# A change to a kernel

A Trainium2 kernel in Tile for eight cores. Each change is traced through the code before it is run; then its result is given, and at the end why.

## The inputs

From the reference program:

~~~python
kernel_name = 'mk_macaron_d1_jaxref_r8_930874'
~~~

The reference program's inputs, by name, type and shape, before any split over the cores:

~~~text
L0_attn_x: bfloat16 [32, 256, 128]
L0_attn_W_qkv: bfloat16 [128, 384]
L0_attn_W_out: bfloat16 [128, 128]
L0_ffn_router_w: bfloat16 [8, 128]
L0_ffn_w1: bfloat16 [128, 1536]
L0_ffn_w2: bfloat16 [1536, 128]
~~~

## The kernel

This version passes the check below.

~~~python
import numpy as np
import concourse.bass as bass
from concourse import mybir
F16 = mybir.dt.float16
BF = mybir.dt.bfloat16
F32 = mybir.dt.float32
ALU = mybir.AluOpType
AF = mybir.ActivationFunctionType
NB = 4
T = 256
WIDTHS = [128] * 4 + [256] * 4
CHUNK_EXPERT = [e for e in range(8) for _ in range(WIDTHS[e] // 128)]
NCH = len(CHUNK_EXPERT)
SUM_SCALE = 1.0 / T
H_SCALE = 0.5
Y_SCALE = 0.5 / H_SCALE ** 2
ORDER = """
    Y100 R10 H100 H101 H100 H101 xT H100 H102 xT H105 H102 H101 setup H105 R10 R10 H102 H103 setup R10 R10 H104 R10
    H103 R10 R10 R10 R10 H105 H104 R11 H103 H113 R10 H114 R10 H113 R11 H104 R10 W H114 W R10 R10 H112 R11 R10 R11 R10
    H110 H112 H114 W R11 W R10 R10 W H110 R10 R11 H125 R10 R11 R10 R11 H112 H132 H125 T1011 R11 T1000 H113 H132 T1010
    T1000 R11 H111 T1100 R11 H123 T1010 R11 H111 T1000 T1001 R11 H123 H110 H132 H111 T1010 R11 R11 T1011 T1001 H125
    H115 R11 H123 T1011 T1001 R11 T1100 H115 T1011 T1101 T1100 T1110 R11 H121 R11 F100 R11 T1110 H124 H121 H115 AT0
    Y110 T1100 R11 H124 AT0 T1110 AT0 H120 R11 H121 AT0 H124 H133 H120 AT0 AT0 H133 T1111 AT0 H122 T1211 T1111 H134
    H122 AT0 T1101 H120 H134 T1210 AT0 H130 T1101 T1200 H133 H135 AT0 H130 H122 T1101 AT0 H135 T1111 AT0 T1200 T1210
    F110 H131 H135 T1210 AT0 AT1 T1201 H130 H131 AT0 T1211 H134 AT1 T1301 AT0 AT0 AT1 Y120 T1201 T1200 AT1 T1210 H131
    AT0 AT1 AT1 T1211 T1201 AT1 AT0 AT0 T1211 AT0 T1311 AT0 AT1 T1300 F120 AT1 AT0 T1300 AT2 Y130 AT0 T1301 AT2 AT1
    AT0 T1300 AT1 T1301 AT1 AT2 T1311 AT0 AT2 AT1 T1310 AT2 T1311 AT0 AT1 T1310 AT2 W AT0 W AT1 AT1 H200 AT2 H203 H200
    R20 AT1 R20 AT2 T1310 H203 AT2 H200 H205 R20 AT1 H203 H205 H202 R20 AT1 AT1 T1301 H202 R20 H205 H201 R20 AT2 T1311
    AT1 R20 H201 H204 F130 R20 AT1 H204 H202 AT2 Y200 AT2 W W R20 AT2 W AT1 AT3 R20 W AT2 AT1 W H204 W R20 AT3 AT2 W W
    AT1 R20 R20 AT2 AT3 R20 AT1 R20 H201 AT3 W R20 R20 W AT1 R20 AT2 AT3 AT3 R20 H212 R20 AT3 H214 T2010 T2010 H212
    H214 R21 R21 AT3 T2010 AT2 T2000 H214 T2000 R21 H213 R21 AT3 R21 H215 R21 R21 R21 T2000 AT2 AT2 T2011 T2011 H215
    H213 T2000 T2011 AT3 T2010 H212 T2001 AT3 R21 AT3 AT2 H211 AT3 R21 AT2 T2001 H213 H211 H210 W R21 AT2 AT3 T2001
    H211 R21 R21 T2011 AT2 H215 R21 AT3 W AT3 W R21 W AT2 W W F200 R21 R21 H210 R21 AT2 AT3 F200 Y210 R21 AT2 AT3 H210
    R21 AT3 H225 AT3 R22 AT3 R22 H220 H225 T2110 T2100 R22 R22 R22 T2110 H220 R22 T2100 H224 H225 T2110 AT3 R22 R22
    H223 H220 R22 T2100 AT3 H224 T2110 R22 H223 T2101 T2101 R22 AT3 H222 H223 R22 R22 H221 T2101 AT3 H224 W W R22 H222
    H221 AT3 T2101 R22 AT3 T2111 H221 R22 R22 R22 H233 R22 R22 H232 T2111 H233 R23 H222 R23 T2210 H232 H231 H233 R23
    T2111 R23 T2210 H232 H231 H234 T2211 R23 H234 R23 H231 H235 F210 R23 T2201 T2211 R23 T2200 R23 Y220 H235 H230
    T2200 T2201 R23 F210 H230 H235 R23 H234 T2200 R23 R23 H230 T2210 T2201 R23 R23 T2310 R23 R23 T2311 T2310 T2201 R23
    T2311 T2211 R23 R23 T2300 T2310 F220 T2301 T2311 F220 T2300 Y231 T2310 T2301 T2311 T2300 W W T2301 W W F231 W Y230
    T2300 T2301 F230 F230 F231
""".split()
POOL_SQUARES = """
    H100 H102 H104 H105 H110 H114 H115 H122 H124 H125 H131 H135 H200 H201 H202 H204 H205 H210 H212 H213 H215 H221 H222
    H224 H225 H232 H235
""".split()
ACT_HALVES = """
    T1011 T1100 T1101 T1210 T1211 T1301 T1311 T2000 T2010 T2011 T2101 T2110 T2201
""".split()
DVE_COPIES = """
    AT0.6 AT0.8 AT1.6 AT2.26 AT2.6 AT2.8 AT3.20 F120.0 F231.0 H100.1 H101.1 H105.1 H114.1 H115.1 H120.1 H124.1 H201.1
    H214.1 H215.1 H222.1 H224.1
""".split()
def input_shard_spec():
    return {"L0_attn_x": (("core_a", "core_b", "hbm"), None, None)}
def _bf16(a):
    import ml_dtypes
    return np.asarray(a, np.float32).astype(ml_dtypes.bfloat16)
def _const_bf():
    ident = np.eye(128)
    center = np.eye(128) - 1.0 / 128
    ones = np.full((128, 2), 1.0 / 128)
    return _bf16(np.concatenate([ident, center, ones], 1))
def _const_f16():
    ident = np.eye(128, dtype=np.float32)
    inv = 1.0 / 500000.0 ** (np.arange(0, 8, 2, dtype=np.float32) / 8)
    t = 2 * np.arange(128)[:, None] + np.arange(2)[None, :]
    ang = t.astype(np.float32)[:, :, None] * inv[None, None, :]
    ang = np.tile(np.concatenate([ang, ang], -1), (1, 1, 16))
    cos, sin = np.cos(ang), np.sin(ang) * np.tile(np.repeat([-1.0, 1.0], 4), 16)
    sc = 8 ** -0.5
    cs = np.concatenate([cos * sc, cos, sin * sc, sin], -1).reshape(128, 1024)
    c = np.arange(128)
    blk = (c[:, None] // 8 == c[None, :] // 8) * SUM_SCALE
    return np.concatenate([ident, ident / Y_SCALE, cs, blk, blk], 1).astype(np.float16)
def kernel(tc, ins, outs):
    nc = tc.nc
    x, out = ins["L0_attn_x"], outs[0]
    with (
        tc.sbuf_pool(name="const", bufs=1) as cp,
        tc.sbuf_pool(name="work", bufs=1) as wp,
        tc.sbuf_pool(name="keep", bufs=1) as kp,
        tc.psum_pool(name="ph", bufs=2) as ph,
        tc.psum_pool(name="pt", bufs=2) as pt,
        tc.psum_pool(name="pm", bufs=1) as pm,
    ):
        nc.scalar.preload_act_table_set("natural_log_exp_and_others")
        w1 = cp.tile([128, 1536], BF, name="w1")
        nc.scalar.dma_start(out=w1[:, 0:512], in_=ins["L0_ffn_w1"][:, 0:512])
        nc.scalar.dma_start(out=w1[:, 512:1536], in_=ins["L0_ffn_w1"][:, 512:1536])
        cb = cp.tile([128, 258], BF, name="cb")
        nc.sync.dma_start(out=cb[:], in_=nc.inline_tensor(_const_bf(), name="ctab_bf")[:, :])
        identb, center, onesb = cb[:, 0:128], cb[:, 128:256], cb[:, 256:257]
        x_sb = kp.tile([128, NB, 2, 128], BF, name="x_sb")
        xv = x[:, :, :].rearrange("b (p n) d -> p b n d", n=2)
        nc.sync.dma_start(out=x_sb[:, 0:2], in_=xv[:, 0:2])
        rw = cp.tile([8, 128], BF, name="rw")
        nc.sync.dma_start(out=rw[:], in_=ins["L0_ffn_router_w"][:, :])
        const = cp.tile([128, 1536], F16, name="const")
        cdram = nc.inline_tensor(_const_f16(), name="ctab")
        nc.sync.dma_start(out=const[:, 0:256], in_=cdram[:, 0:256])
        nc.sync.dma_start(out=x_sb[:, 2:4], in_=xv[:, 2:4])
        ident, identy = const[:, 0:128], const[:, 128:256]
        cs = const[:, 256:1280].rearrange("p (n c) -> p n c", n=2)
        kvmask = const[:, 1280:1536]
        w2 = cp.tile([128, NCH, 128], BF, name="w2")
        nc.scalar.dma_start(out=w2[:], in_=ins["L0_ffn_w2"].rearrange("(c p) d -> p c d", p=128))
        wqkv = cp.tile([128, 384], BF, name="wqkv")
        nc.sync.dma_start(out=wqkv[:], in_=ins["L0_attn_W_qkv"][:, :])
        nc.sync.dma_start(out=const[:, 256:1536], in_=cdram[:, 256:1536])
        wout = cp.tile([128, 128], BF, name="wout")
        nc.sync.dma_start(out=wout[:], in_=ins["L0_attn_W_out"][:, :])
        eps = cp.tile([128, 1], F32, name="eps")
        nc.gpsimd.memset(eps[:], 1e-5)
        zero = cp.tile([128, 512], BF, name="zero")
        nc.vector.memset(zero[:], 0.0)
        warm = pt.tile([128, 512], F32, name="warm", tag="ye")
        for i in range(7):
            nc.tensor.matmul(warm[:], lhsT=zero[:, 0:128], rhs=zero[:], start=True, stop=True)
        xT0 = kp.tile([128, 2, 4, 128], F16, name="xT0")
        w1c = cp.tile([128, 1536], F16, name="w1c")
        def transpose_x(grp):
            tp = pm.tile([128, 4, 128], BF, name=f"tp{grp}", tag="m0")
            for n in range(4):
                nc.tensor.transpose(tp[:, n], x_sb[:, 2 * grp + n // 2, n % 2], identb)
            yield
            nc.vector.tensor_copy(xT0[:, grp], tp[:])
            yield
        def center_w1(k, eng):
            wps = ph.tile([128, 512], F32, name=f"wps{k}", tag="h") if k < 2 else pt.tile([128, 512], F32, name=f"wps{k}", tag="ye")
            nc.tensor.matmul(wps[:], lhsT=center, rhs=w1[:, k * 512:(k + 1) * 512], start=True, stop=True)
            dst = w1c[:, k * 512:(k + 1) * 512]
            if eng is nc.scalar:
                nc.scalar.activation(dst, wps[:], AF.Copy, scale=H_SCALE)
            else:
                eng.tensor_scalar(dst, wps[:], H_SCALE, None, ALU.mult)
        list(transpose_x(0))
        center_w1(0, nc.scalar)
        center_w1(1, nc.vector)
        center_w1(2, nc.scalar)
        def router_weights():
            rst = wp.tile([8, 6], F32, name="rst")
            rmv = wp.tile([8, 2], F32, name="rmv")
            nc.vector.bn_stats(rst[:], rw[:])
            nc.vector.bn_aggr(rmv[:], rst[:])
            rwc = wp.tile([8, 128], F32, name="rwc")
            nc.vector.tensor_scalar(rwc[:], rw[:], rmv[:, 0:1], None, ALU.subtract)
            rwh = wp.tile([8, 2, 128], F16, name="rwh")
            nc.vector.tensor_copy(rwh[:, 0], rwc[:])
            nc.vector.tensor_tensor(rwh[:, 1], rwc[:], rwh[:, 0], ALU.subtract)
            rwt_ps = pm.tile([128, 2, 8], F16, name="rwt_ps", tag="m0")
            for i in range(2):
                nc.tensor.transpose(rwt_ps[:, i], rwh[:, i], ident[0:8, 0:8])
            nc.vector.tensor_copy(rwt[:], rwt_ps[:])
        wall = cp.tile([128, 384], F16, name="wall")
        qkv = [kp.tile([128, 2, 512], F16, name=f"qkv{b}") for b in range(NB)]
        for b in range(NB):
            nc.gpsimd.memset(qkv[b][:, :, 384:512], 1.0)
        def setup_attn():
            wps = pm.tile([128, 384], F32, name="wqps", tag="m0")
            nc.tensor.matmul(wps[:], lhsT=center, rhs=wqkv[:], start=True, stop=True)
            yield
            nc.scalar.activation(wall[:], wps[:], AF.Copy)
            yield
        open_y = []
        def keep_warm():
            while True:
                if open_y:
                    nc.tensor.matmul(open_y[0], lhsT=zero[:, 0:128], rhs=zero[:, 0:open_y[0].shape[1] * 128], start=False, stop=False)
                yield
        def stream_tag(b):
            return f"m{b % 3}"
        def squares(xT, nt, xc, name):
            sq = wp.tile([128, nt, 128], BF, name=f"sq{name}")
            nc.scalar.activation(sq[:].rearrange("p n t -> p (n t)"), xc, AF.Square)
            return sq
        def stats(sq, nt, st, name):
            for i in range(nt):
                nc.tensor.matmul(st[:, i:i + 1], lhsT=sq[:, i], rhs=onesb, start=True, stop=True)
            yield
            lv = wp.tile([128, nt], F32, name=f"lv{name}")
            nc.scalar.activation(lv[:], st, AF.Ln, bias=eps[:])
            yield
            rs = wp.tile([128, nt], F32, name=f"rs{name}")
            nc.scalar.activation(rs[:], lv[:], AF.Exp, scale=-0.5)
            yield
            return lv, rs
        def router(xT, nt, c, name, tag=None):
            w = nt * 128
            if nt == 2:
                ps = pm.tile([128, w + 9 * nt], F32, name=f"xc{name}", tag=tag)
                xc, st, lg = ps[:, 0:w], ps[:, w:w + nt], ps[:, w + nt:]
            else:
                ps = pm.tile([128, w], F32, name=f"xc{name}", tag="m2")
                ps2 = pm.tile([128, 9 * nt], F32, name=f"lg{name}", tag="m1")
                xc, st, lg = ps[:], ps2[:, 0:nt], ps2[:, nt:]
            lg = lg.rearrange("p (n e) -> p n e", e=8)
            nc.tensor.matmul(xc, lhsT=center, rhs=xT.rearrange("p n t -> p (n t)"), start=True, stop=True)
            yield
            for i in range(nt):
                nc.tensor.matmul(lg[:, i], lhsT=xT[:, i], rhs=rwt[:, 0], start=True, stop=False)
                nc.tensor.matmul(lg[:, i], lhsT=xT[:, i], rhs=rwt[:, 1], start=False, stop=True)
            yield
            sq = squares(xT, nt, xc, name)
            yield
            z = wp.tile([128, nt, 16], F32, name=f"z{name}")
            nc.vector.tensor_copy(z[:, :, 0:8], lg)
            yield
            for i in range(nt):
                nc.vector.max(z[:, i, 8:16], z[:, i, 0:8])
                yield
            mask = wp.tile([128, nt, 8], F32, name=f"mask{name}")
            nc.vector.tensor_tensor(mask[:], z[:, :, 0:8], z[:, :, 9:10].to_broadcast([128, nt, 8]), ALU.is_ge)
            yield
            lv, rs = yield from stats(sq, nt, st, name)
            p = wp.tile([128, nt, 10], F32, name=f"p{name}")
            nc.vector.tensor_tensor(p[:], z[:, :, 0:10], rs[:, :, None].to_broadcast([128, nt, 10]), ALU.mult)
            yield
            nc.scalar.activation(p[:], p[:], AF.Exp, scale=-1.0)
            yield
            nc.scalar.activation(rs[:], lv[:], AF.Exp, scale=-1.0)
            yield
            nc.vector.tensor_scalar(p[:], p[:], 1e30, 1.0, ALU.min, ALU.add)
            yield
            nc.vector.reciprocal(p[:], p[:])
            yield
            den = wp.tile([128, nt], F32, name=f"den{name}")
            nc.vector.scalar_tensor_tensor(den[:], p[:, :, 8], 1e-20, p[:, :, 9], ALU.add, ALU.add)
            yield
            nc.vector.tensor_tensor(mask[:], p[:, :, 0:8], mask[:], ALU.mult)
            yield
            nc.vector.reciprocal(den[:], den[:])
            yield
            nc.vector.tensor_tensor(den[:], den[:], rs[:], ALU.mult)
            yield
            nc.vector.tensor_tensor(c, mask[:], den[:, :, None].to_broadcast([128, nt, 8]), ALU.mult)
            yield
        def hidden(xT, g, k, pool, tag):
            h = ph.tile([128, 2, T], F32, name=f"h{tag}{k}", tag="h")
            for i in range(2):
                c = 2 * k + i
                nc.tensor.matmul(h[:, i], lhsT=w1c[:, c * 128:(c + 1) * 128], rhs=xT.rearrange("p n t -> p (n t)"), start=True, stop=True)
            yield
            r = wp.tile([128, 2, T], F16, name=f"r{tag}{k}", tag=f"r_{tag}", bufs=4)
            if f"H{tag}{k}.1" in DVE_COPIES:
                nc.vector.tensor_scalar(r[:], h[:], 0.0, None, ALU.max)
            else:
                nc.scalar.activation(r[:], h[:], AF.Relu)
            yield
            eng = nc.gpsimd if pool else nc.vector
            eng.tensor_tensor(g[:, 2 * k:2 * k + 2], r[:], r[:], ALU.mult)
            yield
        def combine_half(y, g, c, t, half, final, by_act, late, ffn, tag):
            cc = c[:, t, half * 4:half * 4 + 4]
            diag = ident
            if by_act:
                dg = wp.tile([128, 4, 128], F16, name=f"dg{tag}{t}{half}", tag=f"dg{tag}{t}{half}")
                nc.gpsimd.tensor_tensor(dg[:], ident[:, None, :].to_broadcast([128, 4, 128]), cc[:, :, None].to_broadcast([128, 4, 128]), ALU.mult)
                yield
            ye = pt.tile([128, 4, 128], F32, name=f"ye{tag}{t}{half}", tag="ye")
            for k in ((0, 1, 2, 3) if half == 0 else range(4, NCH)):
                e = CHUNK_EXPERT[k]
                nc.tensor.matmul(ye[:, e % 4], lhsT=g[:, k, t * 128:(t + 1) * 128], rhs=w2[:, k],
                                 start=(k == 0 or CHUNK_EXPERT[k - 1] != e), stop=(k == NCH - 1 or CHUNK_EXPERT[k + 1] != e))
            yield
            pe = wp.tile([128, 4, 128], F16, name=f"pe{tag}{t}{half}", tag=f"pe_{tag}", bufs=4 if late else 3)
            if by_act or (late and half):
                nc.scalar.activation(pe[:], ye[:], AF.Copy)
            elif late:
                nc.vector.tensor_copy(pe[:], ye[:])
            else:
                nc.vector.tensor_tensor(pe[:], ye[:], cc[:, :, None].to_broadcast([128, 4, 128]), ALU.mult)
            yield
            if late:
                for e in range(4):
                    if half:
                        nc.scalar.activation(pe[:, e], pe[:, e], AF.Copy, scale=cc[:, e:e + 1])
                    else:
                        nc.vector.tensor_scalar(pe[:, e], pe[:, e], cc[:, e:e + 1], None, ALU.mult)
                yield
            for e in range(4):
                diag = dg[:, e] if by_act else ident
                lhsT, rhs = (pe[:, e], diag) if ffn == 1 else (diag, pe[:, e])
                nc.tensor.matmul(y[0][:, t], lhsT=lhsT, rhs=rhs, start=False, stop=(final and e == 3))
            if final:
                open_y.clear()
            yield
        def evacuate(task, step, dst, src, scale=None):
            if f"{task}.{step}" not in DVE_COPIES:
                nc.scalar.activation(dst, src, AF.Copy, scale=1.0 if scale is None else scale)
            elif scale is None:
                nc.vector.tensor_copy(dst, src)
            else:
                nc.vector.tensor_scalar(dst, src, scale, None, ALU.mult)
        def attn(xT, x2, name):
            tag = stream_tag(int(name))
            ps = pm.tile([128, 258], F32, name=f"xcb{name}", tag=tag)
            nc.tensor.matmul(ps[:, 0:256], lhsT=center, rhs=xT.rearrange("p n t -> p (n t)"), start=True, stop=True)
            yield
            sq = squares(xT, 2, ps[:, 0:256], f"b{name}")
            yield
            _, rs = yield from stats(sq, 2, ps[:, 256:258], f"b{name}")
            qv = qkv[int(name)]
            for n in range(2):
                qkps = pm.tile([128, 384], F32, name=f"qkps{name}{n}", tag=tag)
                nc.tensor.matmul(qkps[:], lhsT=xT[:, n], rhs=wall[:], start=True, stop=True)
                yield
                evacuate(f"AT{name}", 6 + 2 * n, qv[:, n, 0:384], qkps[:], rs[:, n:n + 1])
                yield
            qk = wp.tile([128, 2, 256], F16, name=f"qk{name}", tag=f"qk_{name}", bufs=1)
            rot = wp.tile([128, 2, 256], F16, name=f"rot{name}", tag=f"rot_{name}", bufs=1)
            nc.vector.tensor_tensor(qk[:], qv[:, :, 0:256], cs[:, :, 0:256], ALU.mult)
            yield
            src, sn, dst = (a.rearrange("p n (h s j) -> p n h s j", s=2, j=4) for a in (qv[:, :, 0:256], cs[:, :, 256:512], rot[:]))
            for i in range(2):
                nc.vector.tensor_tensor(dst[:, :, :, i], src[:, :, :, 1 - i], sn[:, :, :, i], ALU.mult)
                yield
            nc.vector.tensor_tensor(qk[:], qk[:], rot[:], ALU.add)
            yield
            ex = wp.tile([128, 2, 256], F16, name=f"ex{name}", tag=f"ex_{name}", bufs=1)
            nc.vector.tensor_scalar(ex[:], qk[:], 0.0, None, ALU.min)
            yield
            nc.vector.tensor_scalar(qk[:], qk[:], 0.0, None, ALU.max)
            yield
            nc.scalar.activation(ex[:], ex[:], AF.Exp)
            yield
            f = wp.tile([128, 2, 256], F16, name=f"f{name}", tag=f"f_{name}", bufs=1)
            nc.vector.tensor_tensor(f[:], qk[:], ex[:], ALU.add)
            yield
            kq = pm.tile([128, 512], F32, name=f"kq{name}", tag=tag)
            kv, qtp = kq[:, 0:256], kq[:, 256:512].rearrange("p (n t) -> p n t", n=2)
            for n in range(2):
                nc.tensor.matmul(kv, lhsT=f[:, n, 128:256], rhs=qv[:, n, 256:512], start=(n == 0), stop=(n == 1))
            yield
            for n in range(2):
                nc.tensor.matmul(qtp[:, n], lhsT=f[:, n, 0:128], rhs=ident, start=True, stop=True)
            yield
            kvm = wp.tile([128, 256], F16, name=f"kvm{name}", tag=f"kvm_{name}", bufs=1)
            nc.vector.tensor_tensor(kvm[:], kv, kvmask, ALU.mult)
            yield
            qt = wp.tile([128, 256], F16, name=f"qt{name}", tag=f"qt_{name}", bufs=1)
            evacuate(f"AT{name}", 20, qt[:], kq[:, 256:512])
            yield
            nd = pm.tile([128, 2, 256], F32, name=f"nd{name}", tag=tag)
            nc.tensor.matmul(nd[:, 1], lhsT=kvm[:, 128:256], rhs=qt[:], start=True, stop=True)
            nc.tensor.matmul(nd[:, 0], lhsT=kvm[:, 0:128], rhs=qt[:], start=True, stop=True)
            yield
            rec = wp.tile([128, 256], F32, name=f"rec{name}", tag=f"rec_{name}", bufs=1)
            nc.scalar.activation(rec[:], nd[:, 1], AF.Ln)
            yield
            nc.scalar.activation(rec[:], rec[:], AF.Exp, scale=-1.0)
            yield
            ot = wp.tile([128, 256], F16, name=f"ot{name}", tag=f"ot_{name}", bufs=1)
            nc.vector.scalar_tensor_tensor(ot[:], rec[:], 1e6 / SUM_SCALE, nd[:, 0], ALU.min, ALU.mult)
            yield
            ap = pm.tile([128, 2, 128], F32, name=f"ap{name}", tag=tag)
            nc.tensor.matmul(ap[:], lhsT=ident, rhs=xT, start=True, stop=False)
            nc.tensor.matmul(ap[:], lhsT=wout[:], rhs=ot[:], start=False, stop=True)
            yield
            evacuate(f"AT{name}", 26, x2, ap[:])
            yield
        def start1(y, xT, b):
            y.append(pt.tile([128, 2, 128], F32, name=f"ya{b}", tag="y", bufs=1))
            nc.tensor.matmul(y[0][:], lhsT=identy, rhs=xT, start=True, stop=False)
            open_y[:] = [y[0][:]]
            yield
        def end1(y, x1, b):
            evacuate(f"F1{b}0", 0, x1, y[0][:], Y_SCALE)
            yield
        PARTS = {b: ((0,), (1,)) if b == NB - 1 else ((0, 1),) for b in range(NB)}
        every = [kp.tile([128, 8, 2, 128], BF, name=f"every{b}") for b in range(NB)]
        recv = {}
        def start2(y, x2, b, part):
            y.append(pt.tile([128, 2, 128], F32, name=f"yc{b}{part[0]}", tag="y", bufs=1))
            for t in part:
                nc.tensor.matmul(y[0][:, t], lhsT=x2[:, t], rhs=identy, start=(t == part[0]), stop=False)
            open_y[:] = [y[0][:, part[0]:part[-1] + 1]]
            yield
        def end2(y, b, part, cc):
            n0, n = part[0], len(part)
            mine = kp.tile([128, n, 128], BF, name=f"mine{b}{n0}")
            evacuate(f"F2{b}{n0}", 0, mine[:], y[0][:, n0:n0 + n], Y_SCALE)
            yield
            dst = every[b][:, :, n0:n0 + n].rearrange("p r n d -> p r (n d)")
            cc.remote_dma_broadcast_einops(dst, mine[:].rearrange("p n d -> p (n d)"), remote_sem=recv[b, n0], repeat="R p f -> S p R f")
            cc.wait_inc(recv[b, n0], 16, acquire=[dst])
            if part == PARTS[b][-1]:
                nc.sync.dma_start(out=out.rearrange("(r b) (p n) d -> b p r n d", b=NB, n=2)[b], in_=every[b][:])
            yield
        def tiles(name):
            return [kp.tile([128, 2, 128], F16, name=f"{name}{b}") for b in range(NB)]
        x1, x2 = tiles("x1_"), tiles("x2_")
        g1 = [kp.tile([128, NCH, T], F16, name=f"g1_{b}") for b in range(NB)]
        g2 = g1
        c1 = [kp.tile([128, 4, 8], F16, name=f"c1_{g}") for g in range(2)]
        c2 = [kp.tile([128, 2, 8], F32 if b == 3 else F16, name=f"c2_{b}") for b in range(NB)]
        def x0(b):
            return xT0[:, b // 2, 2 * (b % 2):2 * (b % 2) + 2]
        rwt = cp.tile([128, 2, 8], F16, name="rwt")
        router_weights()
        tasks = {
            "xT": transpose_x(1), "setup": setup_attn(),
            "R10": router(xT0[:, 0], 4, c1[0][:], "a0"), "R11": router(xT0[:, 1], 4, c1[1][:], "a1"),
        }
        sends = [(b, p[0]) for b in range(NB) for p in PARTS[b]]
        engines = {mybir.EngineType.PE, mybir.EngineType.Pool, mybir.EngineType.Activation, mybir.EngineType.DVE}
        with (
            tc.collective(replica_groups=[list(range(8))], shared_outs=[e[:] for e in every], sems=len(sends)) as cc,
            tc.manual_schedule(engines=engines),
        ):
            recv.update(zip(sends, cc.sems))
            for b in range(NB):
                tasks[f"AT{b}"] = attn(x1[b][:], x2[b][:], f"{b}")
                tasks[f"R2{b}"] = router(x2[b][:], 2, c2[b][:], f"c{b}", stream_tag(b))
                for ffn, xT, g in ((1, x0(b), g1[b]), (2, x2[b][:], g2[b])):
                    for k in range(6):
                        t = f"H{ffn}{b}{k}"
                        tasks[t] = hidden(xT, g, k, t in POOL_SQUARES, f"{ffn}{b}")
                    c = c1[b // 2][:, 2 * (b % 2):2 * (b % 2) + 2] if ffn == 1 else c2[b][:]
                    for part in ((0, 1),) if ffn == 1 else PARTS[b]:
                        y, p = [], f"{ffn}{b}{part[0]}"
                        tasks["Y" + p] = start1(y, xT, b) if ffn == 1 else start2(y, xT, b, part)
                        tasks["F" + p] = end1(y, x1[b][:], b) if ffn == 1 else end2(y, b, part, cc)
                        for half in range(2):
                            for n in part:
                                t = f"T{ffn}{b}{n}{half}"
                                tasks[t] = combine_half(y, g, c, n, half, half == 1 and n == part[-1], t in ACT_HALVES,
                                                        ffn == 2 and b == NB - 1, ffn, f"{ffn}{b}")
            tasks["W"] = keep_warm()
            for t in ORDER:
                next(tasks[t])
~~~

## The check

Each version is built for the chip and then run in the instruction-level simulator with its race detector on. The run must end, and the outputs must be finite and agree with the reference within bounds. A version can fail by a data race, a semaphore race, a deadlock, NaN or inf, wrong values, a read of memory that it has not written, or a refusal by the build. The simulator fills memory that was never written with NaN and refuses most reads of bytes that still belong to an earlier tile. Tile gives a tile its slot at its first write; tiles of one tag take their slots in the order in which the code first writes them, while other ready work may be reordered; a deadlock over slots is found when the kernel is built. The race detector takes semaphore waits and drains, with what follows from them, as order. Queue order serves between TensorE's matmuls and transposes, except in the row-tile case below; on another engine it does not order a compute instruction's write after an earlier compute instruction's read, whatever the distance. It also counts as data races, when nothing orders them, two engines on one PSUM bank and 32-partition quadrant, reads included; two matmuls from different row tiles of one tiling mode into one bank and quadrant; and two Pool instructions in which different Q7 cores both read or both write the same 16 partitions, the cores being counted from each operand's start partition. A wait on an engine's compute instruction covers its earlier compute instructions. Most reads of SBUF or PSUM bytes last written under another tensor's name are refused, padding included.

## Change 1, to the kernel above

~~~diff
--- before.py
+++ after.py
@@ -15,40 +15,40 @@
 H_SCALE = 0.5
 Y_SCALE = 0.5 / H_SCALE ** 2
 ORDER = """
-    Y100 R10 H100 H101 H100 H101 xT H100 H102 xT H105 H102 H101 setup H105 R10 R10 H102 H103 setup R10 R10 H104 R10
-    H103 R10 R10 R10 R10 H105 H104 R11 H103 H113 R10 H114 R10 H113 R11 H104 R10 W H114 W R10 R10 H112 R11 R10 R11 R10
-    H110 H112 H114 W R11 W R10 R10 W H110 R10 R11 H125 R10 R11 R10 R11 H112 H132 H125 T1011 R11 T1000 H113 H132 T1010
-    T1000 R11 H111 T1100 R11 H123 T1010 R11 H111 T1000 T1001 R11 H123 H110 H132 H111 T1010 R11 R11 T1011 T1001 H125
-    H115 R11 H123 T1011 T1001 R11 T1100 H115 T1011 T1101 T1100 T1110 R11 H121 R11 F100 R11 T1110 H124 H121 H115 AT0
-    Y110 T1100 R11 H124 AT0 T1110 AT0 H120 R11 H121 AT0 H124 H133 H120 AT0 AT0 H133 T1111 AT0 H122 T1211 T1111 H134
-    H122 AT0 T1101 H120 H134 T1210 AT0 H130 T1101 T1200 H133 H135 AT0 H130 H122 T1101 AT0 H135 T1111 AT0 T1200 T1210
-    F110 H131 H135 T1210 AT0 AT1 T1201 H130 H131 AT0 T1211 H134 AT1 T1301 AT0 AT0 AT1 Y120 T1201 T1200 AT1 T1210 H131
-    AT0 AT1 AT1 T1211 T1201 AT1 AT0 AT0 T1211 AT0 T1311 AT0 AT1 T1300 F120 AT1 AT0 T1300 AT2 Y130 AT0 T1301 AT2 AT1
-    AT0 T1300 AT1 T1301 AT1 AT2 T1311 AT0 AT2 AT1 T1310 AT2 T1311 AT0 AT1 T1310 AT2 W AT0 W AT1 AT1 H200 AT2 H203 H200
-    R20 AT1 R20 AT2 T1310 H203 AT2 H200 H205 R20 AT1 H203 H205 H202 R20 AT1 AT1 T1301 H202 R20 H205 H201 R20 AT2 T1311
-    AT1 R20 H201 H204 F130 R20 AT1 H204 H202 AT2 Y200 AT2 W W R20 AT2 W AT1 AT3 R20 W AT2 AT1 W H204 W R20 AT3 AT2 W W
-    AT1 R20 R20 AT2 AT3 R20 AT1 R20 H201 AT3 W R20 R20 W AT1 R20 AT2 AT3 AT3 R20 H212 R20 AT3 H214 T2010 T2010 H212
-    H214 R21 R21 AT3 T2010 AT2 T2000 H214 T2000 R21 H213 R21 AT3 R21 H215 R21 R21 R21 T2000 AT2 AT2 T2011 T2011 H215
-    H213 T2000 T2011 AT3 T2010 H212 T2001 AT3 R21 AT3 AT2 H211 AT3 R21 AT2 T2001 H213 H211 H210 W R21 AT2 AT3 T2001
-    H211 R21 R21 T2011 AT2 H215 R21 AT3 W AT3 W R21 W AT2 W W F200 R21 R21 H210 R21 AT2 AT3 F200 Y210 R21 AT2 AT3 H210
-    R21 AT3 H225 AT3 R22 AT3 R22 H220 H225 T2110 T2100 R22 R22 R22 T2110 H220 R22 T2100 H224 H225 T2110 AT3 R22 R22
-    H223 H220 R22 T2100 AT3 H224 T2110 R22 H223 T2101 T2101 R22 AT3 H222 H223 R22 R22 H221 T2101 AT3 H224 W W R22 H222
-    H221 AT3 T2101 R22 AT3 T2111 H221 R22 R22 R22 H233 R22 R22 H232 T2111 H233 R23 H222 R23 T2210 H232 H231 H233 R23
-    T2111 R23 T2210 H232 H231 H234 T2211 R23 H234 R23 H231 H235 F210 R23 T2201 T2211 R23 T2200 R23 Y220 H235 H230
-    T2200 T2201 R23 F210 H230 H235 R23 H234 T2200 R23 R23 H230 T2210 T2201 R23 R23 T2310 R23 R23 T2311 T2310 T2201 R23
-    T2311 T2211 R23 R23 T2300 T2310 F220 T2301 T2311 F220 T2300 Y231 T2310 T2301 T2311 T2300 W W T2301 W W F231 W Y230
-    T2300 T2301 F230 F230 F231
+    Y100 R10 H101 H100 H101 H100 H103 setup H101 H103 H105 H100 W setup H105 H103 R10 R10 T1010 T1000 R10 R10 xT R10
+    R10 R10 H102 H105 R10 R10 xT H104 R10 H102 R11 R10 H104 R11 R10 H102 H113 R11 R11 H104 H112 R11 R10 R11 W R11 R10
+    R11 H113 R10 R11 R11 W R10 W R11 H112 H113 H114 R10 R10 R10 W R11 R10 H114 R10 H123 R11 T1000 R11 H112 R11 H110
+    H123 T1010 T1000 T1001 R11 H110 D1100 T1010 T1001 T1011 D1110 H115 R11 H110 T1001 T1011 H115 H111 W R11 R11 H111
+    R11 T1011 H114 H123 H132 R11 H115 F100 H125 H132 R11 H111 AT0 T1111 D1211 H125 AT0 T1100 H132 T1111 AT0 Y110 H121
+    AT0 T1100 H120 T1110 AT0 H125 H120 AT0 T1100 T1110 AT0 T1101 H121 H120 H124 D1210 T1101 AT0 T1110 H124 H121 H122
+    AT0 T1101 H122 T1111 H124 H134 AT0 D1200 F110 T1200 AT0 H134 H135 AT0 D1310 H122 AT1 T1200 T1210 AT0 H133 H134 AT1
+    H135 Y120 T1200 T1210 AT1 T1201 AT0 AT1 H133 D1300 AT1 AT1 T1211 AT0 AT0 T1201 H133 T1210 AT1 H130 AT0 H131 T1211
+    H135 AT1 AT0 H130 H131 AT0 T1201 AT1 AT0 T1211 H131 T1301 AT0 H130 F120 AT1 AT0 AT1 AT2 AT1 Y130 AT0 T1311 T1301
+    AT2 AT0 AT1 AT2 T1300 AT2 AT0 AT2 AT2 AT1 T1300 T1311 AT0 AT2 T1300 AT0 T1310 AT1 AT1 AT2 H203 AT2 H200 AT1 R20
+    H203 R20 AT2 AT1 H200 AT2 AT1 H203 H205 AT1 R20 R20 H204 H205 AT1 T1310 AT1 R20 H200 H205 H204 H202 R20 T1310 AT2
+    AT1 R20 R20 T1301 AT2 H202 H201 H204 AT2 T1311 R20 H201 AT2 W W F130 W W R20 AT1 H202 H201 Y200 AT2 AT3 R20 AT1
+    T2010 R20 R20 T2000 AT3 AT2 AT1 R20 AT3 R20 AT2 AT3 AT1 AT2 AT3 R20 AT3 R20 R20 H214 AT2 AT3 H212 R20 AT2 R21 H214
+    R21 R20 H212 AT3 AT2 D2010 T2010 H213 H212 T2000 D2000 H215 T2011 R21 R21 H215 D2001 H213 T2000 T2011 T2010 AT3
+    H214 T2001 AT2 H215 H211 R21 AT2 R21 AT3 H210 H213 T2001 R21 R21 W AT3 W AT2 R21 H211 T2001 AT3 T2011 R21 AT3 H210
+    T2101 R21 AT3 F200 H211 AT2 H210 R21 R21 T2111 AT3 AT3 R21 R21 Y210 AT2 W R21 R21 W R21 F200 AT3 H224 R21 R22 R22
+    R21 H225 H224 T2101 D2111 AT3 T2111 AT3 H220 AT3 H224 R22 T2100 R22 AT3 H225 T2110 T2100 H220 AT3 H225 H221 R22
+    R22 AT3 T2100 R22 H221 R22 H222 AT3 W T2110 W D2110 AT3 H223 R22 H221 H222 H220 AT3 T2110 R22 H223 AT3 T2101 R22
+    T2111 H222 H232 H223 R22 R22 F210 T2210 H232 R22 R23 R23 R22 Y220 H231 R23 R23 R22 R22 H232 H233 R22 R23 H231 R22
+    T2201 R23 R22 R23 T2210 H233 R23 H234 F210 R23 D2200 T2201 H230 H234 T2200 D2211 H231 R23 H230 H235 R23 H234 T2211
+    H233 T2200 H230 R23 H235 R23 T2200 T2310 R23 T2211 T2210 H235 T2201 R23 T2310 T2311 R23 T2211 R23 R23 T2311 T2300
+    R23 R23 W F220 T2310 T2301 T2311 F220 T2300 Y231 T2310 T2301 T2311 T2300 W W T2301 W W F231 W W Y230 T2300 T2301
+    F230 F230 F231
 """.split()
 POOL_SQUARES = """
-    H100 H102 H104 H105 H110 H114 H115 H122 H124 H125 H131 H135 H200 H201 H202 H204 H205 H210 H212 H213 H215 H221 H222
-    H224 H225 H232 H235
+    H103 H104 H105 H110 H112 H113 H121 H123 H125 H131 H132 H133 H134 H200 H202 H203 H204 H210 H213 H214 H220 H223 H224
+    H225 H232 H233
 """.split()
 ACT_HALVES = """
-    T1011 T1100 T1101 T1210 T1211 T1301 T1311 T2000 T2010 T2011 T2101 T2110 T2201
+    T1100 T1110 T1200 T1210 T1211 T1300 T1310 T2000 T2001 T2010 T2110 T2111 T2200 T2211
 """.split()
 DVE_COPIES = """
-    AT0.6 AT0.8 AT1.6 AT2.26 AT2.6 AT2.8 AT3.20 F120.0 F231.0 H100.1 H101.1 H105.1 H114.1 H115.1 H120.1 H124.1 H201.1
-    H214.1 H215.1 H222.1 H224.1
+    AT0.26 AT0.6 AT0.8 AT1.26 AT2.20 AT3.20 AT3.26 F130.0 F210.0 F231.0 H100.1 H101.1 H102.1 H105.1 H110.1 H125.1
+    H131.1 H133.1 H135.1 H205.1 H212.1 H215.1 H221.1 H235.1
 """.split()
 def input_shard_spec():
     return {"L0_attn_x": (("core_a", "core_b", "hbm"), None, None)}
@@ -249,13 +249,13 @@
             eng = nc.gpsimd if pool else nc.vector
             eng.tensor_tensor(g[:, 2 * k:2 * k + 2], r[:], r[:], ALU.mult)
             yield
-        def combine_half(y, g, c, t, half, final, by_act, late, ffn, tag):
+        def diagonals(c, t, half, dg):
+            dg.append(wp.tile([128, 4, 128], F16, name=f"dg{len(diags)}"))
+            nc.gpsimd.affine_select(dg[0][:], c[:, t, half * 4:half * 4 + 4, None].to_broadcast([128, 4, 128]),
+                                    [[0, 4], [1, 128]], ALU.is_equal, nothing, base=0, channel_multiplier=-1)
+            yield
+        def combine_half(y, g, c, t, half, final, dg, late, ffn, tag):
             cc = c[:, t, half * 4:half * 4 + 4]
-            diag = ident
-            if by_act:
-                dg = wp.tile([128, 4, 128], F16, name=f"dg{tag}{t}{half}", tag=f"dg{tag}{t}{half}")
-                nc.gpsimd.tensor_tensor(dg[:], ident[:, None, :].to_broadcast([128, 4, 128]), cc[:, :, None].to_broadcast([128, 4, 128]), ALU.mult)
-                yield
             ye = pt.tile([128, 4, 128], F32, name=f"ye{tag}{t}{half}", tag="ye")
             for k in ((0, 1, 2, 3) if half == 0 else range(4, NCH)):
                 e = CHUNK_EXPERT[k]
@@ -263,7 +263,7 @@
                                  start=(k == 0 or CHUNK_EXPERT[k - 1] != e), stop=(k == NCH - 1 or CHUNK_EXPERT[k + 1] != e))
             yield
             pe = wp.tile([128, 4, 128], F16, name=f"pe{tag}{t}{half}", tag=f"pe_{tag}", bufs=4 if late else 3)
-            if by_act or (late and half):
+            if dg is not None or (late and half):
                 nc.scalar.activation(pe[:], ye[:], AF.Copy)
             elif late:
                 nc.vector.tensor_copy(pe[:], ye[:])
@@ -278,7 +278,7 @@
                         nc.vector.tensor_scalar(pe[:, e], pe[:, e], cc[:, e:e + 1], None, ALU.mult)
                 yield
             for e in range(4):
-                diag = dg[:, e] if by_act else ident
+                diag = dg[0][:, e] if dg is not None else ident
                 lhsT, rhs = (pe[:, e], diag) if ffn == 1 else (diag, pe[:, e])
                 nc.tensor.matmul(y[0][:, t], lhsT=lhsT, rhs=rhs, start=False, stop=(final and e == 3))
             if final:
@@ -395,6 +395,8 @@
         c2 = [kp.tile([128, 2, 8], F32 if b == 3 else F16, name=f"c2_{b}") for b in range(NB)]
         def x0(b):
             return xT0[:, b // 2, 2 * (b % 2):2 * (b % 2) + 2]
+        diags = {}
+        nothing = nc.gpsimd.to_reg(0.0)
         rwt = cp.tile([128, 2, 8], F16, name="rwt")
         router_weights()
         tasks = {
@@ -423,7 +425,10 @@
                         for half in range(2):
                             for n in part:
                                 t = f"T{ffn}{b}{n}{half}"
-                                tasks[t] = combine_half(y, g, c, n, half, half == 1 and n == part[-1], t in ACT_HALVES,
+                                if t in ACT_HALVES:
+                                    diags[t] = []
+                                    tasks["D" + t[1:]] = diagonals(c, n, half, diags[t])
+                                tasks[t] = combine_half(y, g, c, n, half, half == 1 and n == part[-1], diags.get(t),
                                                         ffn == 2 and b == NB - 1, ffn, f"{ffn}{b}")
             tasks["W"] = keep_warm()
             for t in ORDER:
~~~

### Trace

Step 1, the hunks in order.
- ORDER is rewritten; it gains fourteen `D...` tokens, and every `T` token named in ACT_HALVES needs one step fewer than before.
- POOL_SQUARES, ACT_HALVES and DVE_COPIES are new lists; they choose engines for the squares, the relu and the copies.
- `diagonals` is a new generator: it allocates a [128, 4, 128] F16 tile in `wp` (bufs=1, no tag) and fills it with `nc.gpsimd.affine_select`.
- `combine_half` loses its own `dg` tile and takes the list `dg`; it tests `dg is not None` and reads `dg[0][:, e]`.
- `diags = {}` and `nothing = nc.gpsimd.to_reg(0.0)` are added.
- The task loop registers `diags[t] = []` and a `D` task for each entry of ACT_HALVES.

Step 2, step counts. The router with nt=4 yields 1 (xc), 1 (lg), 1 (squares), 1 (z), 4 (max), 1 (mask), 3 (stats) and 10 more, which is 22. `hidden` yields 3, `combine_half` 3 (4 when late), a `D` task 1.
R10 in the new ORDER reaches 15 by the end of the second line, and 16, 17, 20, 21, 22 in the third, the last one just before `H123 R11 T1000`. R11 reaches its 22nd step in the fifth line, before `H111 AT0 T1111 D1211`.
The `D` tokens are D1100, D1110, D1211, D1210, D1200, D1310, D1300, D2010, D2000, D2001, D2111, D2110, D2200 and D2211: fourteen, matching the fourteen names in ACT_HALVES. No count disagrees here.

Step 3, does a `D` task read coefficients before they exist? D1100 reads `c1[0]`, since b=1 gives b // 2 = 0, and R10 has finished by then. D1211 reads `c1[1]`, and R11 has just finished. `c[:, t, half * 4:half * 4 + 4, None]` is F16 in SBUF for every listed name, because no T23 half is listed and only `c2[3]` is F32. Those first reads are covered.

Step 4, the meaning of the select. The pattern `[[0, 4], [1, 128]]` with `channel_multiplier=-1` and base 0 gives j - p for column j on partition p. `ALU.is_equal` keeps the coefficient where j = p and puts `nothing`, 0.0, elsewhere. That equals the identity times the coefficient, which the removed `tensor_tensor` made. Source and destination are in SBUF; the Trainium skill (PSUM) bars GpSimd only from PSUM. It does not say more of this instruction's operands.

Step 5, the name of the tile. The line is `dg.append(wp.tile([128, 4, 128], F16, name=f"dg{len(diags)}"))`. Which value does `len(diags)` have when it runs? `diagonals` contains `yield`, so calling it in the task loop runs none of its body. The body runs at the first `next(tasks[t])`, in `for t in ORDER:`, after the loop over b has ended. By then `diags` holds all fourteen keys.
First trip, D1100: the name is "dg14". Second trip, D1110: "dg14". A middle trip, D2010: "dg14". Last, D2211: "dg14". The intended dg1 to dg14 never appear.

Step 6, do equal names mean one slot? No tag is given, so the tag is taken from the name. That this holds with explicit names shows in `every = [kp.tile(..., name=f"every{b}") ...]`: four tiles in a pool of bufs=1, all live together, separated only by name. Tiles with one default tag share `bufs` slots. `wp` has bufs=1, so all fourteen diagonals share one slot of 4 x 128 x 2 = 1024 bytes per partition. The removed code had `tag=f"dg{tag}{t}{half}"`, one slot for each half.
So the first write of each diagonal has to follow the release of the previous one, which depends on every accessor of the previous tile.

Step 7, running the first two. The fourth line of ORDER reads `R11 H110 D1100 T1010 T1001 T1011 D1110 H115 R11 H110`.
- D1100 takes the slot on Pool.
- Its readers are the matmuls in the third step of T1100, `lhsT, rhs = (pe[:, e], diag)`. T1100's first token is in the fifth line (`AT0 T1100 H132`), and its second and third are in the sixth.
- D1110 writes the same slot, so its `affine_select` on Pool waits for those matmuls on PE.

Does that wait merely cost time, or does it close a cycle? Pool's order is fixed under `tc.manual_schedule(engines=engines)`, which lists Pool, PE, Activation and DVE. The question is what T1100 needs from Pool after D1110.

Step 8, the return edge. T1100 is half 0, so its first step multiplies `g[:, k, ...]` for k = 0..3, written by the squares of H110 (chunks 0, 1) and H111 (chunks 2, 3). H110's tokens are the end of the third line (matmul), the one before D1100 (relu), and the one after D1110 (square). H110 is in the new POOL_SQUARES, so `eng = nc.gpsimd if pool else nc.vector` puts that square on Pool, behind D1110. Pool's order is fixed by `tc.manual_schedule`, so the square cannot pass a blocked D1110.
The cycle is: D1110 waits for T1100's accumulation; that waits for the ScalarE copy `pe` of `ye`; that waits for T1100's chunk matmuls; those wait for H110's square; and that stands behind D1110 on Pool. Nothing on another engine can release it. Since slots are allotted as the order is built, the builder should meet it first.

Step 9, the remaining places. F100 precedes Y110 in the fifth line, so the single "y" slot is free for it, and Y110 precedes T1100's third token. At the end, F231's first step evacuates y before Y230, so that slot also turns over. R11's second step, which first writes the m1 tile, comes after R10's 11th step, the last read of R10's statistics. No fault appears in these places, and none of them loosens the Pool cycle.

Step 10, weighing. The select computes the right diagonal, the coefficients come in time and the counts checked agree. The late evaluation of `len(diags)` puts fourteen tiles in one slot, and ORDER places D1110 before D1100's tile has been read, with H110's Pool square behind it. This is certain on the fixed order, before any value could be compared. The remaining doubt is whether the builder would separate or reject repeated names. The forecast is a deadlock over the `dg14` slot, found at build.

Verdict before the run: it deadlocks (chance of passing: 7 in 100).

### Result

The version deadlocked.

~~~text
concourse.bass_interp.DeadlockException: Deadlock detected!
Tile dg14_409 (needed by I-410, InstTensorScalarAffineSelect from kernel.py::254) is waiting for a slot of tag 'dg14' (without tag= or offset=, a tile's tag is its name) of pool 'work' (bufs=1); all of that tag's slots are held by dg14_392.
If the tiles on a line above must be live at the same time, raise bufs= for their tag or give some of them another tag.
Core 0, ins I-415, InstTensorTensor from kernel.py::250 deadlocked waiting for instruction I-410, InstTensorScalarAffineSelect from kernel.py::254 to start in instruction I-415
Core 0, ins I-439, InstTensorTensor from kernel.py::250 deadlocked waiting for instruction I-415, InstTensorTensor from kernel.py::250 to start in instruction I-439
Core 0, ins I-465, InstTensorScalarAffineSelect from kernel.py::254 deadlocked waiting for instruction I-439, InstTensorTensor from kernel.py::250 to start in instruction I-465
Core 0, ins I-465, InstTensorScalarAffineSelect from kernel.py::254 deadlocked waiting for instruction I-410, InstTensorScalarAffineSelect from kernel.py::254 to start in instruction I-465
Core 0, ins I-471, InstMatmult from kernel.py::262 deadlocked waiting for instruction I-415, InstTensorTensor from kernel.py::250 to complete in instruction I-471
Core 0, ins I-472, InstMatmult from kernel.py::262 deadlocked waiting for instruction I-415, InstTensorTensor from kernel.py::250 to complete in instruction I-472
Core 0, ins I-472, InstMatmult from kernel.py::262 deadlocked waiting for instruction I-471, InstMatmult from kernel.py::262 to start in instruction I-472
Core 0, ins I-473, InstMatmult from kernel.py::262 deadlocked waiting for instruction I-472, InstMatmult from kernel.py::262 to start in instruction I-473
Core 0, ins I-474, InstMatmult from kernel.py::262 
~~~

## Trying a fix

Steps 5 to 8 found this fault: `len(diags)` is read late, so dg14_409 (I-410) waits for the one slot that dg14_392 holds, and square I-415 stands behind it with matmuls I-471 and I-472 waiting. The message is cut. Each diagonal needs its own name, bound per task.

~~~diff
--- before.py
+++ after.py
@@ -250,6 +250,6 @@
             eng.tensor_tensor(g[:, 2 * k:2 * k + 2], r[:], r[:], ALU.mult)
             yield
-        def diagonals(c, t, half, dg):
-            dg.append(wp.tile([128, 4, 128], F16, name=f"dg{len(diags)}"))
+        def diagonals(c, t, half, dg, name):
+            dg.append(wp.tile([128, 4, 128], F16, name=f"dg{name}"))
             nc.gpsimd.affine_select(dg[0][:], c[:, t, half * 4:half * 4 + 4, None].to_broadcast([128, 4, 128]),
                                     [[0, 4], [1, 128]], ALU.is_equal, nothing, base=0, channel_multiplier=-1)
@@ -428,5 +428,5 @@
                                 if t in ACT_HALVES:
                                     diags[t] = []
-                                    tasks["D" + t[1:]] = diagonals(c, n, half, diags[t])
+                                    tasks["D" + t[1:]] = diagonals(c, n, half, diags[t], t[1:])
                                 tasks[t] = combine_half(y, g, c, n, half, half == 1 and n == part[-1], diags.get(t),
                                                         ffn == 2 and b == NB - 1, ffn, f"{ffn}{b}")
~~~

The argument is bound when the generator is made, so fourteen names give fourteen slots and no select waits for another diagonal's readers. They take 14 KiB per partition, 1 KiB more than the thirteen tiles of the passing kernel. Each D token precedes its half's third step. The remaining risks are a second slot cycle in the new ORDER and the select's broadcast operand or fill register; both look smaller than the fault removed. Chance of passing: 88 in 100.

The patched version passed the check.

The run confirms that a name bound for each task removes the slot cycle and that the rewritten ORDER completes with the select in place; the patched version was not run on a chip. The patch cures the fault and adds no order. It gives up nothing of the change but SBUF space: fourteen diagonal slots instead of one. The code shows no other tile named from a late count. No run tested the list hunks alone.

## Why change 1 failed

A generator's body starts at its first `next`, and a tile's name is computed when a `next` reaches its line. Without `tag=` or `offset=` a tile's tag is its name, as the message states, so equal names share the `bufs` slots of their pool.

Before the change, `tag=f"dg{tag}{t}{half}"` in `combine_half` used arguments bound for each half. Every diagonal had its own slot, and no Pool write of one waited for the readers of another.

On a chip. The build stops while the instructions are being ordered, so no program exists and nothing reaches a chip.

The trace in hindsight. Two statements are false. Step 5 ends by saying that the intended dg1 to dg14 never appear, but dg14 is the one name that does; dg1 to dg13 never appear. Step 1 says that every `T` token named in ACT_HALVES needs one step fewer than before. That is true of the thirteen names of the old list, which fall from four steps to three; T1110 and the seven other names new to the list took three before and still do.

Apart from step 5's last sentence, steps 5 to 8 hold, and they decided the case. Step 6 inferred from `every{b}` that an untagged tile's tag is its name, and the message states this outright. It also settles step 10's doubt: the builder neither rejects nor separates repeated names. The pass of the patched version supports step 4's reading of the affine select in the simulator.

To carry over. When tile allocation moves into a generator, its name is computed when a `next` reaches that line, not at the call, so read its variables as they stand then, or pass the name in as an argument. If more untagged tiles share a name than the pool has `bufs`, check whether the fixed engine order puts a later tile's first write ahead of work that the earlier tile's readers need.
